# A change to a kernel

A Trainium2 kernel in Tile for eight cores. Each change is traced through the code before it is run; then its result is given, and at the end why.

## The inputs

From the reference program:

~~~python
kernel_name = 'mk_adaln_d1_jaxref_r4_b65933'
~~~

The reference program's inputs, by name, type and shape, before any split over the cores:

~~~text
L0_attn_x: bfloat16 [1, 2048, 512]
L0_attn_Wq: bfloat16 [512, 512]
L0_attn_Wk: bfloat16 [128, 512]
L0_attn_Wv: bfloat16 [128, 512]
L0_attn_Wo: bfloat16 [512, 512]
L0_ffn_router_w: bfloat16 [512, 64]
L0_ffn_router_bias: bfloat16 [64]
L0_ffn_wg: bfloat16 [64, 512, 128]
L0_ffn_wu: bfloat16 [64, 512, 128]
L0_ffn_wd: bfloat16 [64, 128, 512]
L0_ffn_swg: bfloat16 [2, 512, 512]
L0_ffn_swu: bfloat16 [2, 512, 512]
L0_ffn_swd: bfloat16 [2, 512, 512]
L0_c: bfloat16 [1, 512]
L0_wmod: bfloat16 [512, 3072]
~~~

## The kernel

This version passes the check below. Parts that the changes do not touch are left out, as marked.

~~~python
import contextlib
import numpy as np
import ml_dtypes
import concourse.bass as bass
import concourse.tile as tile
from concourse import mybir
BF = mybir.dt.bfloat16
F32 = mybir.dt.float32
F16 = mybir.dt.float16
I32 = mybir.dt.int32
ACT = mybir.ActivationFunctionType
OP = mybir.AluOpType
AX = mybir.AxisListType
NCORE = 8
NEG = -1.0e30
W = 16
X = 8
NX = 8 * X
XU = X
WX = 4
BIG = 1024.0
GROUPS = [list(range(8))]
def input_shard_spec():
    return {}
def _tables():
    bf = ml_dtypes.bfloat16
    p = np.arange(128)
    ident = np.eye(128, dtype=np.float32)
    upper = (p[:, None] < p[None, :]).astype(np.float32) + BIG * ident
    low = np.where(p[:, None] >= p[None, :] + 1, 0.0, NEG)
    diag = np.where(p[:, None] <= p[None, :], 0.0, NEG)
    delta = np.zeros((128, 4, 128), np.float32)
    for g in range(4):
        delta[p % 32 == g, g, :] = 1.0
    delta[p % 32 == 4] = 1.0
    rowadd = np.where(p % 32 == 4, NEG, 0.0)[:, None]
    j = p[None, :]
    mtri = np.concatenate([np.where(j <= p[:, None], 0.0, NEG), np.where(j > p[:, None], 0.0, NEG)], axis=1)
    shared = np.concatenate(
        [ident, upper, low, diag, delta.reshape(128, 512), np.ones((128, 32)), rowadd, mtri],
        axis=1,
    ).astype(bf)
    msink = np.full((8, 128, 2, 128), NEG, np.float32)
    ones = np.zeros((8, 128, 2, 128), np.float32)
    ones[:, p % 32 < 4] = 1.0
    for c in range(8):
        for qt in range(2):
            i = c * 256 + qt * 128 + p
            for s in range(4):
                v = s < i - 255
                for kv in range(4):
                    msink[c, 32 * kv + s, qt, v] = 0.0
    ones[0, p % 32 == 4, 1, :] = 1.0
    pw = np.zeros((8, 128, 8, X), np.float32)
    for c in range(8):
        pw[c, :, c, :] = 8.0 ** np.arange(X)
    keep = np.zeros((8, 128, 2), np.float32)
    keep[1:, :, 0] = 1.0
    keep[0, :, 1] = 1.0
    percore = np.concatenate(
        [msink.reshape(8, 128, 256), ones.reshape(8, 128, 256), keep, pw.reshape(8, 128, NX)],
        axis=2,
    ).astype(bf)
    iw = np.broadcast_to((BIG + np.arange(W))[:, None], (W, 64)).reshape(-1)
# ... lines 65 to 73 left out
def kernel(tc, ins, outs):
# ... lines 75 to 81 left out
    x = ins["L0_attn_x"]
    pid = nc.sync.partition_id()
    own = pid * 256
    mine = pid * 8
    halo = (pid * 256 + 1792) % 2048
    NT = (128 - W) // WX
    with (
        tc.sbuf_pool(name="cst", bufs=1) as cst,
        tc.sbuf_pool(name="wrk", bufs=1) as wrk,
# ... lines 91 to 93 left out
    ):
        att_scope = tc.sbuf_pool(name="att", bufs=1)
        att = att_scope.__enter__()
        def psA(name, dt=F32):
            n = 1024 if dt == F32 else 2048
            return ps.tile([128, n], dt, tag="A", bufs=2, name=name)
        def psB(name, dt=F32):
            n = 512 if dt == F32 else 1024
            return ps.tile([128, n], dt, tag="B", bufs=4, name=name)
        nc.scalar.preload_act_table_set("natural_log_exp_and_others")
        wkr = att.tile([128, 2, 512], BF, name="wkr")
        wqr = att.tile([128, 4, 512], BF, tag="wqr", name="wqr")
        wm = [att.tile([128, 4, 512], BF, name="wm%d" % j) for j in range(6)]
        wmd = ins["L0_wmod"][:, :].rearrange("(p k) n -> p k n", k=4)
        def load_wm(j):
            nc.sync.dma_start(out=wm[j][:], in_=wmd[:, :, j * 512 : (j + 1) * 512])
        xt = wrk.tile([128, 5, 512], BF, tag="xt", name="xt")
        nc.vector.memset(xt[0:32, 4, :], 0.0)
        cT = wrk.tile([128, 4], BF, name="cT")
        nc.scalar.dma_start(out=cT[:], in_=ins["L0_c"][0, :].rearrange("(p k) -> p k", k=4))
        csh = cst.tile([128, 1313], BF, name="csh")
        nc.scalar.dma_start(out=csh[:, 0:128], in_=d_shared[:, 0:128])
        nc.sync.dma_start(out=xt[:, 2:4, :], in_=x[0, bass.ds(own, 256), :].rearrange("(t p) d -> p t d", p=128))
        nc.sync.dma_start(out=xt[:, 0:2, :], in_=x[0, bass.ds(halo, 256), :].rearrange("(t p) d -> p t d", p=128))
        nc.scalar.dma_start(out=xt[0:4, 4, :], in_=x[0, 0:4, :])
        nc.scalar.dma_start(out=wkr[:, 0, :], in_=ins["L0_attn_Wk"][:, :])
        nc.scalar.dma_start(out=wkr[:, 1, :], in_=ins["L0_attn_Wv"][:, :])
        load_wm(0)
        load_wm(1)
        nc.sync.dma_start(out=wqr[:], in_=ins["L0_attn_Wq"][:, :].rearrange("(t p) c -> p t c", p=128))
        ident = csh[:, 0:128]
        upper = csh[:, 128:256]
# ... lines 126 to 130 left out
        cco = cst.tile([128, 514 + NX], BF, name="cco")
        nc.sync.dma_start(out=cco[:], in_=d_core[bass.ds(pid, 1), :, :].rearrange("o p n -> (o p) n"))
        nc.sync.dma_start(out=csh[:, 128:], in_=d_shared[:, 128:])
        msink = cco[:, 0:256].rearrange("p (t n) -> p t n", t=2)
        onesL = cco[:, 256:512].rearrange("p (t n) -> p t n", t=2)
        load_wm(2)
        load_wm(5)
        wor = att.tile([128, 4, 512], BF, name="wor")
        nc.sync.dma_start(out=wor[:], in_=ins["L0_attn_Wo"][:, :].rearrange("(t p) c -> p t c", p=128))
        load_wm(3)
        load_wm(4)
        wd = wrk.tile([128, 8, 512], BF, name="wd")
        nc.sync.dma_start(out=wd[:], in_=ins["L0_ffn_wd"][bass.ds(mine, 8), :, :].rearrange("e f d -> f e d"))
        rwb = wrk.tile([128, 4, 64], BF, name="rwb")
        nc.sync.dma_start(out=rwb[:], in_=ins["L0_ffn_router_w"][:, :].rearrange("(p k) e -> p k e", k=4))
        rbias = cst.tile([128, 64], BF, name="rbias")
        nc.sync.dma_start(out=rbias[:], in_=ins["L0_ffn_router_bias"][None, :].to_broadcast([128, 64]))
        chf = cst.tile([128, 1024 + NX * WX], F16, name="chf")
        nc.sync.dma_start(out=chf[:], in_=d_half[:, :])
        iota_w = chf[:, 0:1024]
        iota_x = chf[:, 1024:]
        ce = cst.tile([64, 64 + NX + NT + 1], F32, name="ce")
        nc.sync.dma_start(out=ce[:], in_=d_e64[:, :])
        blk = ce[:, 0:64]
        xc = ce[:, 64 : 64 + NX]
        thr = ce[:, 64 + NX : 64 + NX + NT]
        elc = ce[:, 64 + NX + NT :]
        swg = wrk.tile([128, 2, 4, 512], BF, tag="swg", name="swg")
        nc.sync.dma_start(out=swg[:], in_=ins["L0_ffn_swg"][:, :, :].rearrange("s (p k) h -> p s k h", k=4))
        swu = wrk.tile([128, 2, 4, 512], BF, tag="swu", name="swu")
        nc.sync.dma_start(out=swu[:], in_=ins["L0_ffn_swu"][:, :, :].rearrange("s (p k) h -> p s k h", k=4))
        wgu = wrk.tile([128, 8, 2, 512], BF, name="wgu")
        for t, wname in enumerate(("L0_ffn_wg", "L0_ffn_wu")):
            nc.sync.dma_start(
                out=wgu[:, :, t, :], in_=ins[wname][bass.ds(mine, 8), :, :].rearrange("e (p k) f -> p e (k f)", k=4)
            )
        swd = wrk.tile([128, 8, 512], BF, name="swd")
        nc.sync.dma_start(out=swd[:], in_=ins["L0_ffn_swd"][:, :, :].rearrange("s (j p) d -> p (s j) d", p=128))
        scopes.enter_context(
            tc.manual_schedule(
                engines={
                    mybir.EngineType.PE,
                    mybir.EngineType.Activation,
                    mybir.EngineType.DVE,
                    mybir.EngineType.Pool,
                }
            )
        )
        mx = [att.tile([128, 128], BF, name="mx%d" % q) for q in range(2)]
        for qt in range(2):
            nc.gpsimd.memset(mx[qt][:], 0.0)
        zero = cst.tile([128, 512], BF, name="zero")
        nc.vector.memset(zero[:], 0.0)
        warm = psA("warm")
        def fill(ap, n):
            for _ in range(n):
                nc.tensor.matmul(ap, lhsT=zero[:, 0:128], rhs=zero[:, 0 : ap.shape[-1]], start=True, stop=True)
        fill(warm[:, 0:512], 13)
        eps = cst.tile([128, 1], F32, name="eps")
        nc.vector.memset(eps[:], 1e-5)
        cf = wrk.tile([128, 4], F32, name="cf")
        nc.vector.tensor_copy(cf[:], cT[:])
        ex = wrk.tile([128, 4], F32, name="ex")
        nc.scalar.activation(ex[:], cf[:], ACT.Exp, scale=-1.0)
        nc.vector.tensor_scalar(out=ex[:], in0=ex[:], scalar1=1.0, scalar2=None, op0=OP.add)
        rc = wrk.tile([128, 4], F32, name="rc")
        nc.vector.reciprocal(rc[:], ex[:])
        sc = wrk.tile([128, 4], F32, name="sc")
        nc.vector.tensor_tensor(out=sc[:], in0=cf[:], in1=rc[:], op=OP.mult)
        shl = wrk.tile([128, 4, 2], BF, name="shl")
        nc.vector.tensor_copy(shl[:, :, 0], sc[:])
        nc.vector.tensor_tensor(out=shl[:, :, 1], in0=sc[:], in1=shl[:, :, 0], op=OP.subtract)
        def mod_mm(pm, n, j, strided):
            for ch in range(4):
                cols = slice(ch, 512, 4) if strided else slice(ch * 128, ch * 128 + 128)
                for k in range(4):
                    nc.tensor.matmul(
                        pm[:, 8 * n + 2 * ch : 8 * n + 2 * ch + 2],
                        lhsT=wm[j][:, k, cols],
                        rhs=shl[:, k, :],
                        start=(k == 0),
                        stop=(k == 3),
                    )
        def mod_sum(pm, n, name):
            r = wrk.tile([128, 4 * n], F32, name=name)
            nc.vector.tensor_reduce(
                out=r[:], in_=pm[:, 0 : 8 * n].rearrange("p (c t) -> p c t", t=2), axis=AX.X, op=OP.add
            )
            return r
        mv1 = wrk.tile([128, 5, 2], F32, name="mv1")
        rs1 = wrk.tile([128, 5], F32, name="rs1")
        xn = att.tile([128, 5, 512], BF, name="xn")
        def ln1_stats(t):
            st = rot.tile([128, 6], F32, name="st1", bufs=4)
            n = 32 if t == 4 else 128
            nc.vector.bn_stats(st[0:n], xt[0:n, t, :])
            nc.vector.bn_aggr(mv1[0:n, t, :], st[0:n])
        def ln1_rstd(a, b):
            lnv = rot.tile([128, 5], F32, name="lnv")
            n = 32 if a == 4 else 128
            nc.scalar.activation(lnv[0:n, a:b], mv1[0:n, a:b, 1], ACT.Ln, bias=eps[0:n])
            nc.scalar.activation(rs1[0:n, a:b], lnv[0:n, a:b], ACT.Exp, scale=-0.5)
        nb1 = wrk.tile([128, 5], F32, name="nb1")
        def ln1_norm_act(t):
            nc.vector.tensor_scalar(
                out=nb1[:, t : t + 1], in0=mv1[:, t, 0:1], scalar1=rs1[:, t : t + 1], scalar2=-1.0, op0=OP.mult, op1=OP.mult
            )
            nc.scalar.activation(xn[:, t, :], xt[:, t, :], ACT.Identity, scale=rs1[:, t : t + 1], bias=nb1[:, t : t + 1])
        def ln1_norm(t, eng):
            n = 32 if t == 4 else 128
            eng.tensor_scalar(
                out=xn[0:n, t, :], in0=xt[0:n, t, :], scalar1=mv1[0:n, t, 0:1], scalar2=rs1[0:n, t : t + 1],
                op0=OP.subtract, op1=OP.mult,
            )
        wqT = att.tile([128, 4, 512], BF, name="wqT")
        hT = att.tile([128, 4, 544], BF, name="hT")
        wkT = att.tile([128, 4, 2, 128], BF, name="wkT")
        def wk_transpose():
            pt = psA("pt_wk", BF)
            for hh in range(2):
                for c in range(4):
                    nc.tensor.transpose(pt[:, hh * 1024 + c * 128 : hh * 1024 + (c + 1) * 128], wkr[:, hh, c:512:4], ident)
            nc.scalar.activation(
                wkT[:].rearrange("p c h n -> p h c n"),
                pt[:].rearrange("p (h n) -> p h n", h=2)[:, :, 0:512].rearrange("p h (c n) -> p h c n", c=4),
                ACT.Copy,
            )
        ph = [psB("pt_h", BF) for c in range(4)]
        def h_transpose(t):
            n = 32 if t == 4 else 128
            for c in range(4):
                nc.tensor.transpose(ph[c][:, t * 128 : t * 128 + n], xn[0:n, t, c:512:4], ident[0:n, 0:n])
# ... lines 263 to 291 left out
        def wqT_copy(c):
            wo_ = wqT[:, c, :].rearrange("p (g v d) -> p g v d", g=4, v=4)
            wi_ = pwq[:, c * 512 : (c + 1) * 512].rearrange("p (v g d) -> p g v d", g=4, v=4)
            if c < 2:
                nc.scalar.activation(wo_, wi_, ACT.Copy)
            else:
                nc.vector.tensor_copy(wo_, wi_)
        ca = wrk.tile([128, 4], F32, name="ca")
        nc.vector.tensor_scalar(out=ca[:], in0=m1[:, 4:8], scalar1=1.0, scalar2=None, op0=OP.add)
        for c in range(4):
            if c % 2 == 0:
                nc.vector.tensor_scalar(
                    out=hT[:, c, :], in0=ph[c][:, 0:544], scalar1=ca[:, c : c + 1], scalar2=m1[:, c : c + 1], op0=OP.mult, op1=OP.add
                )
            else:
# ... lines 307 to 309 left out
        kT = att.tile([128, 544], BF, name="kT")
# ... lines 311 to 315 left out
        k0 = wrk.tile([128, 1], F32, name="k0")
        nc.vector.tensor_tensor(out=k0[:], in0=pk[:, 512:513], in1=cco[:, 513:514], op=OP.mult)
        nc.scalar.activation(kT[:, 256:512], pk[:, 256:512], ACT.Copy)
        keep = wrk.tile([128, 1], F32, name="keep")
        nc.gpsimd.tensor_copy(keep[:], cco[:, 512:513])
        for n0, n1 in ((0, 256), (512, 544)):
            nc.vector.tensor_scalar(out=kT[:, n0:n1], in0=pk[:, n0:n1], scalar1=keep[:], scalar2=k0[:], op0=OP.mult, op1=OP.add)
        qT = att.tile([128, 4, 256], BF, name="qT")
        for g2 in range(2):
# ... lines 325 to 340 left out
        V = att.tile([128, 5, 128], BF, name="V")
# ... lines 342 to 348 left out
        R = [att.tile([128, 512], BF, name="R%d" % q) for q in range(2)]
        pT = [att.tile([128, 3, 4, 512], BF, name="pT%d" % q) for q in range(2)]
        pTs = [att.tile([128, 512], BF, name="pTs%d" % q) for q in range(2)]
        x1 = wrk.tile([128, 2, 512], F32, name="x1")
        def max_unit(qt, u, fill=True):
# ... lines 354 to 356 left out
            def s_mm(c0, c1, k0, start, stop):
                for kk in range(2):
                    r = slice(32 * (2 * k2 + kk), 32 * (2 * k2 + kk) + 32)
                    nc.tensor.matmul(
                        pA[:, kk * 512 + c0 : kk * 512 + c1],
                        lhsT=qT[r, g, base : base + 128],
                        rhs=kT[r, k0 : k0 + c1 - c0],
                        start=start,
                        stop=stop,
                    )
# ... lines 367 to 384 left out
        def max_end(qt, k2):
            pt = psB("pt_m", BF)
            r = slice(64 * k2, 64 * k2 + 64)
            nc.tensor.transpose(pt[r, 0:128], mx[qt][:, r], ident)
            nc.vector.scalar_tensor_tensor(
                out=R[qt][r, :].rearrange("p (g q) -> p g q", g=4),
                in0=pt[r, None, 0:128].to_broadcast([64, 4, 128]),
                scalar=csh[r, 1056:1057],
                in1=delta[r, :].rearrange("p (g q) -> p g q", g=4),
                op0=OP.add,
                op1=OP.mult,
            )
        def exp_unit(qt, u, wide):
# ... lines 398 to 405 left out
            for kk in range(2):
                r = slice(32 * (2 * k2 + kk), 32 * (2 * k2 + kk) + 32)
                nc.tensor.matmul(os[kk], lhsT=kT[r, key : key + 128], rhs=qT[r, :, qt * 128 : (qt + 1) * 128], start=True, stop=False)
            for kk in range(2):
                r = slice(32 * (2 * k2 + kk), 32 * (2 * k2 + kk) + 32)
                nc.tensor.matmul(os[kk], lhsT=onesL[r, var, :], rhs=R[qt][r, :], start=False, stop=True)
            if wide:
# ... lines 413 to 423 left out
        def sink_unit(qt):
            pB = psB("pSs")
            for kv in range(4):
                r = slice(32 * kv, 32 * kv + 32)
                nc.tensor.matmul(
                    pB[r, :], lhsT=kT[r, 512:544], rhs=qT[r, :, qt * 128 : (qt + 1) * 128], start=True, stop=False
                )
            for kv in range(4):
                r = slice(32 * kv, 32 * kv + 32)
                nc.tensor.matmul(pB[r, :], lhsT=onesL[r, 0, 0:32], rhs=R[qt][r, :], start=False, stop=False)
            for kv in range(4):
                r = slice(32 * kv, 32 * kv + 32)
                nc.tensor.matmul(
                    pB[r, :], lhsT=ident[r, r], rhs=msink[r, qt, None, :].to_broadcast([32, 4, 128]), start=False, stop=True
                )
            nc.scalar.activation(pTs[qt][:], pB[:], ACT.Exp)
        YZ = {}
        def yz_alloc(qt):
            YZ[qt] = (psB("pY"), psB("pZ"))
        def yz_unit(qt, kb, first, last):
            pY, pZ = YZ[qt]
            for kv in range(4):
                r = slice(32 * kv, 32 * kv + 32)
                if kb < 3:
                    nc.tensor.matmul(pZ[r, :], lhsT=ones32, rhs=pT[qt][:, kb, kv, :], start=first, stop=last)
                else:
                    nc.tensor.matmul(pZ[r, :], lhsT=ones32[r, :], rhs=pTs[qt][r, :], start=first, stop=last)
            for kv in range(4):
                r = slice(32 * kv, 32 * kv + 32)
                if kb < 3:
                    nc.tensor.matmul(pY[r, :], lhsT=V[:, qt + kb, r], rhs=pT[qt][:, kb, kv, :], start=first, stop=last)
                else:
                    nc.tensor.matmul(pY[r, :], lhsT=V[r, 4, 0:32], rhs=pTs[qt][r, :], start=first, stop=last)
        def att_out(qt):
            pY, pZ = YZ[qt]
            lz = rot.tile([128, 512], F32, name="lz", bufs=1)
            nc.scalar.activation(lz[:], pZ[:], ACT.Ln)
            rec = rot.tile([128, 512], F32, name="rec", bufs=1)
            nc.scalar.activation(rec[:], lz[:], ACT.Exp, scale=-1.0)
            yT = rot.tile([128, 4, 128], BF, name="yT")
            nc.vector.tensor_tensor(out=yT[:].rearrange("p g q -> p (g q)"), in0=pY[:], in1=rec[:], op=OP.mult)
            return yT
        def wo_transpose(g):
            pt = psB("pt_wo", BF)
            for t in range(4):
                nc.tensor.transpose(pt[:, t * 128 : (t + 1) * 128], wop[:, t, g, :], ident)
            nc.scalar.activation(woT[:, g, :], pt[:, 0:512], ACT.Copy)
        def mod_part(pm, n, j, strided, chs):
            for ch in chs:
                cols = slice(ch, 512, 4) if strided else slice(ch * 128, ch * 128 + 128)
                for k in range(4):
                    nc.tensor.matmul(
                        pm[:, 8 * n + 2 * ch : 8 * n + 2 * ch + 2],
                        lhsT=wm[j][:, k, cols],
                        rhs=shl[:, k, :],
                        start=(k == 0),
                        stop=(k == 3),
                    )
# ... lines 482 to 487 left out
        sgn = wrk.tile([128, 4], F32, name="sgn")
        nc.gpsimd.tensor_scalar(out=sgn[:], in0=m2[:], scalar1=0.0, scalar2=-0.5, op0=OP.is_ge, op1=OP.add)
        ab = wrk.tile([128, 4], F32, name="ab")
        nc.gpsimd.tensor_tensor(out=ab[:], in0=m2[:], in1=sgn[:], op=OP.mult)
        nc.gpsimd.tensor_scalar(out=ab[:], in0=ab[:], scalar1=0.125, scalar2=4.0, op0=OP.max, op1=OP.mult)
        gab = wrk.tile([128, 4], F32, name="gab")
        nc.gpsimd.tensor_tensor(out=gab[:], in0=ab[:], in1=sgn[:], op=OP.mult)
        pv4 = psB("pv4")
        for c in range(4):
            for kv in range(4):
                r = slice(32 * kv, 32 * kv + 32)
                nc.tensor.matmul(pv4[r, 0:32], lhsT=hT[:, c, 512:544], rhs=wkT[:, c, 1, r], start=(c == 0), stop=(c == 3))
        nc.scalar.activation(V[:, 4, 0:32], pv4[:, 0:32], ACT.Copy)
        woT = wrk.tile([128, 4, 512], BF, tag="woT", name="woT")
        wop = att.tile([128, 4, 4, 128], BF, tag="wqr", name="wop")
# ... lines 503 to 509 left out
        elh = wrk.tile([64, 1], F16, name="elh")
        nc.gpsimd.tensor_copy(elh[:], elc)
        one64 = wrk.tile([64, 1], F16, name="one64")
        nc.gpsimd.memset(one64[:], 1.0)
        identf = cst.tile([128, 128], F32, name="identf")
        nc.gpsimd.tensor_copy(identf[:], ident)
        rwf = wrk.tile([128, 4, 64], F32, name="rwf")
# ... lines 517 to 520 left out
        def gb_mm(k):
            for i in range(2):
                nc.tensor.matmul(
                    pgb[:], lhsT=shl[:, k, i : i + 1].to_broadcast([128, 128]), rhs=wm[5][:, k, :],
                    start=(k == 0 and i == 0), stop=(k == 3 and i == 1),
                )
# ... lines 527 to 537 left out
        gb = wrk.tile([128, 512], F32, name="gb")
        gbs = rot.tile([128, 512], F32, tag="rec", bufs=1, name="gbs")
        nc.vector.tensor_scalar(out=gbs[:], in0=pgb[:], scalar1=0.0, scalar2=-0.5, op0=OP.is_ge, op1=OP.add)
        nc.vector.tensor_tensor(out=gb[:], in0=pgb[:], in1=gbs[:], op=OP.mult)
        exp_unit(0, 2, False)
# ... lines 543 to 558 left out
        cb_ = wrk.tile([128, 4], F32, name="cb_")
        nc.vector.tensor_scalar(out=cb_[:], in0=m3[:, 4:8], scalar1=1.0, scalar2=None, op0=OP.add)
        sbh = wrk.tile([128, 4, 2], BF, name="sbh")
        nc.vector.tensor_copy(sbh[:, :, 0], sb_)
        nc.vector.tensor_tensor(out=sbh[:, :, 1], in0=sb_, in1=sbh[:, :, 0], op=OP.subtract)
        rwm = wrk.tile([128, 4, 64], F32, name="rwm")
# ... lines 565 to 590 left out
        sbw = wrk.tile([128, 64], F32, name="sbw")
        nc.vector.tensor_copy(sbw[:], psbw[:, 0:64])
        def wd_scale(i):
            nc.vector.scalar_tensor_tensor(out=wd[:, i, :], in0=wd[:, i, :], scalar=4.0, in1=gb[:], op0=OP.mult, op1=OP.mult)
        mv2 = wrk.tile([128, 2, 2], F32, name="mv2")
        xn2 = wrk.tile([128, 2, 512], F32, tag="xn2", name="xn2")
        xn2b = wrk.tile([128, 2, 512], BF, name="xn2b")
        h2f = wrk.tile([128, 2, 512], F32, tag="h2f", name="h2f")
        h2b = wrk.tile([128, 4, 256], BF, name="h2b")
        lg = wrk.tile([128, 2, 64], F32, name="lg")
        t8 = wrk.tile([128, 2, 8], F32, name="t8")
        sel = wrk.tile([128, 2, 64], BF, name="sel")
        comb = wrk.tile([128, 2, 64], BF, name="comb")
        rk = wrk.tile([128, 2, 64], F16, name="rk")
        O = wrk.tile([128, 2, 1024], BF, tag="O", name="O")
        rkTb = wrk.tile([64, 2, 128], F32, name="rkTb")
        cnt = wrk.tile([64, 2], BF, name="cnt")
        cnta = wrk.tile([64, 8, 2], BF, name="cnta")
        def wo_x1(qt, yT):
            pO = psB("pO")
            for g in range(4):
                nc.tensor.matmul(pO[:], lhsT=yT[:, g, :], rhs=woT[:, g, :], start=(g == 0), stop=(g == 3))
            nc.vector.tensor_tensor(out=x1[:, qt, :], in0=pO[:], in1=xt[:, 2 + qt, :], op=OP.add)
        def ln2(h):
            st = rot.tile([128, 6], F32, name="st2")
            nc.vector.bn_stats(st[:], x1[:, h, :])
            nc.vector.bn_aggr(mv2[:, h, :], st[:])
            lnv = rot.tile([128, 1], F32, name="lnv2")
            nc.scalar.activation(lnv[:], mv2[:, h, 1:2], ACT.Ln, bias=eps[:])
            rs = rot.tile([128, 1], F32, name="rs2")
            nc.scalar.activation(rs[:], lnv[:], ACT.Exp, scale=-0.5)
            nc.vector.tensor_scalar(
                out=xn2[:, h, :], in0=x1[:, h, :], scalar1=mv2[:, h, 0:1], scalar2=rs[:], op0=OP.subtract, op1=OP.mult
            )
            (nc.gpsimd if h == 0 else nc.vector).tensor_copy(xn2b[:, h, :], xn2[:, h, :])
        def h2_transpose(h):
            pt = psB("pt_h2")
            for c in range(4):
                nc.tensor.transpose(pt[:, c * 128 : (c + 1) * 128], xn2[:, h, c:512:4], identf[:])
            nc.scalar.activation(h2f[:, h, 0:256], pt[:, 0:256], ACT.Copy)
            nc.vector.tensor_copy(h2f[:, h, 256:512], pt[:, 256:512])
            for c in range(4):
                nc.gpsimd.tensor_scalar(
                    out=h2b[:, c, h * 128 : (h + 1) * 128], in0=h2f[:, h, c * 128 : (c + 1) * 128],
                    scalar1=cb_[:, c : c + 1], scalar2=sb_[:, c : c + 1], op0=OP.mult, op1=OP.add,
                )
        nms = {}
        def router_a(h):
            pl = psB("pl")
            for c in range(4):
                nc.tensor.matmul(pl[:, 0:64], lhsT=h2f[:, h, c * 128 : (c + 1) * 128], rhs=rwm[:, c, :], start=(c == 0), stop=(c == 3))
            nc.vector.tensor_tensor(out=lg[:, h, :], in0=pl[:, 0:64], in1=sbw[:], op=OP.add)
            lb = rot.tile([128, 64], F32, name="lb")
            nc.vector.tensor_tensor(out=lb[:], in0=lg[:, h, :], in1=rbias[:], op=OP.add)
            nc.vector.max(t8[:, h, :], lb[:])
            nm = rot.tile([128, 1], F32, name="nm")
            nms[h] = nm
            nc.vector.tensor_scalar(out=sel[:, h, :], in0=lb[:], scalar1=t8[:, h, 3:4], scalar2=None, op0=OP.is_ge)
            nc.vector.tensor_reduce(out=nm[:], in_=lg[:, h, :], axis=AX.X, op=OP.max, negate=True)
# ... lines 650 to 663 left out
        def weights(h):
            nm = nms[h]
            ee = rot.tile([128, 64], F32, name="ee")
            nc.scalar.activation(ee[:], lg[:, h, :], ACT.Exp, bias=nm[:])
            ew = rot.tile([128, 64], F32, name="ew")
            ss = rot.tile([128, 1], F32, name="ss")
            nc.vector.scalar_tensor_tensor(
                out=ew[:], in0=ee[:], scalar=1.0, in1=sel[:, h, :], op0=OP.mult, op1=OP.mult, accum_out=ss[:]
            )
            rr = rot.tile([128, 1], F32, name="rr")
            nc.vector.reciprocal(rr[:], ss[:])
            nc.vector.tensor_scalar(out=comb[:, h, :], in0=ew[:], scalar1=rr[:], scalar2=None, op0=OP.mult)
# ... lines 676 to 695 left out
        XR = [moe.tile([128, 8, 2, 4, W * 4], BF, name="XR%d" % i) for i in range(2)]
        XRx = moe.tile([128, 8, 2, 4, WX * X], BF, name="XRx")
        XS = [moe.tile([128, 8, 2, 4, W * 4], BF, tag="XS%d" % i, name="XS%d" % i) for i in range(2)]
        XSx = moe.tile([128, 8, 2, 4, WX * X], BF, tag="XSx", name="XSx")
        YR = [moe.tile([128, 8, 512], BF, name="YR%d" % i) for i in range(2)]
        YRx = moe.tile([128, X // 2, 512], BF, name="YRx")
        out_scope = tc.collective(
            replica_groups=GROUPS, shared_outs=[XR[0][:], XR[1][:], XRx[:], cnta[:]], sems=6
        )
        cc = out_scope.__enter__()
        def xchg(slot, dst, src, **kw):
            inc = cc.remote_dma_broadcast_einops(dst, src, remote_sem=cc.sems[slot], **kw)
            cc.wait_inc(cc.sems[slot], inc, acquire=[dst])
        asT = wrk.tile([128, 8, 256], BF, name="asT")
        sh0 = [psA("psh0"), psA("psh1")]
        def shared0_mm(s, jj):
            for t, wt in enumerate((swg, swu)):
                for ch in range(4):
                    nc.tensor.matmul(
                        sh0[s][:, t * 512 + jj * 128 : t * 512 + (jj + 1) * 128], lhsT=wt[:, s, ch, jj * 128 : (jj + 1) * 128],
                        rhs=h2b[:, ch, 0:128], start=(ch == 0), stop=(ch == 3),
                    )
        def shared0_act(s):
            sg = rot.tile([128, 512], BF, name="sgs0", bufs=1)
            nc.scalar.activation(sg[:], sh0[s][:, 0:512], ACT.Silu)
            nc.vector.tensor_tensor(
                out=asT[:, 4 * s : 4 * s + 4, 0:128], in0=sh0[s][:, 512:1024].rearrange("p (j n) -> p j n", j=4),
                in1=sg[:].rearrange("p (j n) -> p j n", j=4), op=OP.mult,
            )
        def shared_up(h, j):
            s, jj = j // 4, j % 4
            t = slice(h * 128, h * 128 + 128)
            pg = psB("psh")
            for ch in range(4):
                nc.tensor.matmul(
                    pg[:, 0:128], lhsT=swg[:, s, ch, jj * 128 : (jj + 1) * 128], rhs=h2b[:, ch, t], start=(ch == 0), stop=(ch == 3)
                )
            for ch in range(4):
                nc.tensor.matmul(
                    pg[:, 128:256], lhsT=swu[:, s, ch, jj * 128 : (jj + 1) * 128], rhs=h2b[:, ch, t], start=(ch == 0), stop=(ch == 3)
                )
            sg = rot.tile([128, 128], BF, name="sgs", bufs=3)
            nc.scalar.activation(sg[:], pg[:, 0:128], ACT.Silu)
            nc.vector.tensor_tensor(out=asT[:, j, t], in0=pg[:, 128:256], in1=sg[:], op=OP.mult)
        def evac_mod(dst, src, ch, act):
            if act:
                nc.scalar.activation(dst, src, ACT.Identity, scale=cb_[:, ch : ch + 1], bias=sb_[:, ch : ch + 1])
            else:
                nc.vector.tensor_scalar(
                    out=dst, in0=src, scalar1=cb_[:, ch : ch + 1], scalar2=sb_[:, ch : ch + 1], op0=OP.mult, op1=OP.add
                )
        def dispatch(half, h):
            Ov = O[:, h, :].rearrange("p (w c e) -> p w c e", w=W, c=8)[:, :, :, 4 * half : 4 * half + 4]
            for ch in range(4):
                pd = psB("pd")
                nc.tensor.matmul(pd[:], lhsT=xn2b[:, h, ch:512:4], rhs=Ov, start=True, stop=True)
                evac_mod(
                    XS[half][:, :, h, ch, :].rearrange("p c (w e) -> p w c e", w=W),
                    pd[:].rearrange("p (w c e) -> p w c e", w=W, c=8),
                    ch,
                    ch < 3 if h == 0 else ch % 2 == 0,
                )
        def send(half, h):
            xchg(
                2 * h + half,
                XR[half][:, :, h].rearrange("p r c n -> p r (c n)"),
                XS[half][:, :, h].rearrange("p r c n -> p r (c n)"),
                rearrange="R p S f -> S p R f",
            )
# ... lines 765 to 773 left out
        send(0, 0)
        router_a(1)
        dispatch(1, 0)
        router_b(1)
        send(1, 0)
        xchg(4, cnta[:], cnt[:], repeat="R p f -> S p R f")
        weights(0)
        weights(1)
        nc.scalar.preload_act_table_set("silu_and_others")
        for jj in range(4):
            shared0_mm(1, jj)
        shared0_mm(0, 3)
        dispatch(0, 1)
        send(0, 1)
        dispatch(1, 1)
        send(1, 1)
        PT = moe.tile([128, 2, 8, 128], BF, name="PT")
        PTx = moe.tile([128, 2, X // 2, 128], BF, name="PTx")
        Ow = moe.tile([128, 2, 8, 128], BF, name="Ow")
        OwX = moe.tile([128, 2, X // 2, 128], BF, name="OwX")
        nc.gpsimd.memset(OwX[:], 0.0)
        def spread(h):
            nc.gpsimd.tensor_tensor(
                out=Ow[:, h, :, :].rearrange("p e (c w) -> p w c e", c=8),
                in0=O[:, h, :].rearrange("p (w c e) -> p w c e", w=W, c=8),
                in1=comb[:, h, None, :].to_broadcast([128, W, 64]).rearrange("p w (c e) -> p w c e", c=8),
                op=OP.mult,
            )
        spread(0)
        pc = psB("pt_c", BF)
        for h in range(2):
            nc.tensor.transpose(pc[0:64, h * 128 : (h + 1) * 128], comb[:, h, :], ident)
        shared_up(1, 0)
        mxc = wrk.tile([64, 1], F32, name="mxc")
        nc.vector.tensor_reduce(out=mxc[:], in_=cnta[:].rearrange("p r h -> p (r h)"), axis=AX.X, op=OP.max)
        gj = wrk.tile([64, NT], F32, name="gj")
        ge = wrk.tile([64, 1], F32, name="ge")
        nc.vector.tensor_scalar(out=gj[:], in0=thr, scalar1=mxc[:], scalar2=0.0, op0=OP.is_lt, op1=OP.add, accum_out=ge[:])
        combT = wrk.tile([64, 256], F16, name="combT")
        nc.vector.tensor_copy(combT[:], pc[0:64, 0:256])
        shared_up(1, 1)
        pX = psB("pX0")
        nc.tensor.matmul(pX[0:64, 0:1], lhsT=blk, rhs=ge[:], start=True, stop=True)
        x0 = wrk.tile([64, 3], F32, name="x0")
        nc.vector.tensor_copy(x0[:, 0:1], pX[0:64, 0:1])
        nc.vector.tensor_tensor(out=x0[:, 1:2], in0=x0[:, 0:1], in1=ge[:], op=OP.add)
        nc.vector.tensor_scalar(
            out=x0[:, 2:3], in0=x0[:, 0:1], scalar1=float(WX), scalar2=float(1 - W - BIG), op0=OP.mult, op1=OP.add
        )
        ovf = wrk.tile([64, 1], F16, name="ovf")
        nc.vector.tensor_scalar(out=ovf[:], in0=x0[:, 1:2], scalar1=float(XU), scalar2=None, op0=OP.is_gt)
        Sa = wrk.tile([64, NX], F32, name="Sa")
        nc.vector.tensor_scalar(out=Sa[:], in0=xc, scalar1=x0[:, 0:1], scalar2=None, op0=OP.is_ge)
        S = wrk.tile([64, NX], F16, name="S")
        nc.vector.scalar_tensor_tensor(out=S[:], in0=xc, scalar=x0[:, 1:2], in1=Sa[:], op0=OP.is_lt, op1=OP.mult)
        rkT = wrk.tile([64, 256], F16, name="rkT")
        nc.vector.tensor_scalar(out=rkT[:], in0=rkTb[:].rearrange("p h t -> p (h t)"), scalar1=x0[:, 2:3], scalar2=None, op0=OP.add)
        shared0_act(0)
        shared0_act(1)
        shared_up(1, 2)
        shared_up(1, 3)
        Ox = wrk.tile([128, 2, NX * WX], BF, name="Ox")
        R2 = wrk.tile([128, 2, NX], F16, name="R2")
        Wx = wrk.tile([128, 2, NX], BF, name="Wx")
        elw = wrk.tile([1, NX], F32, name="elw")
        elp = wrk.tile([1, 1], F32, name="elp")
        eli = wrk.tile([1, 1], I32, name="eli")
        pr2 = psB("pr2")
        for h in range(2):
            nc.tensor.matmul(pr2[:, h * NX : (h + 1) * NX], lhsT=rkT[:, h * 128 : (h + 1) * 128], rhs=S[:], start=True, stop=True)
        for h in range(2):
            nc.tensor.matmul(pr2[:, (2 + h) * NX : (3 + h) * NX], lhsT=combT[:, h * 128 : (h + 1) * 128], rhs=S[:], start=True, stop=True)
        nc.tensor.matmul(pr2[0:1, 4 * NX : 5 * NX], lhsT=elh[:], rhs=S[:], start=True, stop=True)
        nc.tensor.matmul(pr2[0:1, 5 * NX : 5 * NX + 1], lhsT=ovf[:], rhs=one64[:], start=True, stop=True)
        nc.vector.tensor_copy(R2[:].rearrange("p h n -> p (h n)"), pr2[:, 0 : 2 * NX])
        for h in range(2):
            nc.vector.tensor_tensor(
                out=Ox[:, h, :].rearrange("p (w n) -> p w n", w=WX),
                in0=R2[:, h, None, :].to_broadcast([128, WX, NX]),
                in1=iota_x.rearrange("p (w n) -> p w n", w=WX),
                op=OP.is_equal,
            )
        nc.vector.tensor_copy(Wx[:].rearrange("p h n -> p (h n)"), pr2[:, 2 * NX : 4 * NX])
        nc.vector.scalar_tensor_tensor(
            out=elw[:], in0=pr2[0:1, 4 * NX : 5 * NX], scalar=1.0, in1=cco[0:1, 514:], op0=OP.mult, op1=OP.mult, accum_out=elp[:]
        )
        nc.vector.tensor_copy(eli[:], elp[:])
        flg = wrk.tile([1, 1], I32, name="flg")
        nc.vector.tensor_copy(flg[:], pr2[0:1, 5 * NX : 5 * NX + 1])
        shared_up(1, 4)
        shared_up(1, 5)
        for h in range(2):
            for ch in range(4):
                pd = psB("pdx")
                nc.tensor.matmul(pd[:, 0 : NX * WX], lhsT=xn2b[:, h, ch:512:4], rhs=Ox[:, h, :], start=True, stop=True)
                evac_mod(
                    XSx[:, :, h, ch, :].rearrange("p c (w e) -> p w c e", w=WX),
                    pd[:, 0 : NX * WX].rearrange("p (w c e) -> p w c e", w=WX, c=8),
                    ch,
                    ch % 2 == 0,
                )
        xchg(5, XRx[:].rearrange("p r h c n -> p r (h c n)"), XSx[:].rearrange("p r h c n -> p r (h c n)"), rearrange="R p S f -> S p R f")
        for i in range(5, 8):
            wd_scale(i)
        spread(1)
        out_scope.__exit__(None, None, None)
        for h in range(2):
            for q in range(2):
                ov = OwX[:, h, :, :].rearrange("p x (q c t w) -> p q w c x t", q=2, c=8, t=2)[:, q, :, :, :, h]
                nc.gpsimd.tensor_tensor(
                    out=ov,
                    in0=Ox[:, h, :].rearrange("p (w c x q) -> p q w c x", w=WX, c=8, q=2)[:, q],
                    in1=Wx[:, h, None, :].to_broadcast([128, WX, NX]).rearrange("p w (c x q) -> p q w c x", c=8, q=2)[:, q],
                    op=OP.mult,
                )
        shared_up(1, 6)
        shared_up(1, 7)
        gw = [wrk.tile([128, 2, 1024], BF, tag=t, name="gw_" + t) for t in ("woT", "xn2", "h2f", "O")]
        gd = [wrk.tile([128, 5, 512], BF, tag="xt", name="gd0"), moe.tile([128, 4, 512], BF, tag="XSx", name="gd1")]
        wordv = nc.vector.value_load(eli[0:1, 0:1], min_val=0, max_val=8**X - 1)
        wordp = nc.gpsimd.value_load(eli[0:1, 0:1], min_val=0, max_val=8**X - 1)
        def granule_weights(xx):
            ev = (wordv >> (3 * xx)) & 7
            nc.vector.tensor_copy(gw[xx // 2][:, xx % 2, :], wgu[:, bass.ds(ev, 1), :, :].rearrange("p o t n -> p (o t n)"))
        for xx in range(X):
            ep = (wordp >> (3 * xx)) & 7
            nc.gpsimd.tensor_copy(gd[xx // 4][:, xx % 4, :], wd[:, bass.ds(ep, 1), :].rearrange("p o n -> p (o n)"))
        def pt_b(h):
            pt = psB("pt_o", BF)
            for e in range(8):
                nc.tensor.transpose(pt[:, e * 128 : (e + 1) * 128], Ow[:, h, e, :], ident)
            nc.scalar.activation(PT[:, h, :, :].rearrange("p e t -> p (e t)"), pt[:], ACT.Copy)
        def pt_c(h):
            ptx = psB("pt_ox", BF)
            for xx in range(X // 2):
                nc.tensor.transpose(ptx[:, xx * 128 : (xx + 1) * 128], OwX[:, h, xx, :], ident)
            nc.scalar.activation(PTx[:, h, :, :].rearrange("p e t -> p (e t)"), ptx[:, 0 : X // 2 * 128], ACT.Copy)
        fina = [
            wrk.tile([128, 8, 512], BF, tag="swg", name="fina0"),
            wrk.tile([128, 8, 512], BF, tag="swu", name="fina1"),
        ]
        cc = scopes.enter_context(
            tc.collective(
                replica_groups=GROUPS, shared_outs=[YR[0][:], YR[1][:], YRx[:], fina[0][:], fina[1][:]], sems=5
            )
        )
        YS = [moe.tile([128, 8, 512], BF, tag="XS%d" % i, name="YS%d" % i) for i in range(2)]
        YSx = moe.tile([64, 2, X // 2, 512], BF, name="YSx")
        acts = {}
        def expert_up(u):
            if u < 8:
                half, e4, e = u // 4, u % 4, u
                xv = XR[half][:].rearrange("p r h c (w e) -> p c e (r h) w", e=4)
                pg = psB("pge")
                for ch in range(4):
                    nc.tensor.matmul(pg[:, 0:256], lhsT=wgu[:, e, 0, ch * 128 : (ch + 1) * 128], rhs=xv[:, ch, e4], start=(ch == 0), stop=(ch == 3))
                for ch in range(4):
                    nc.tensor.matmul(pg[:, 256:512], lhsT=wgu[:, e, 1, ch * 128 : (ch + 1) * 128], rhs=xv[:, ch, e4], start=(ch == 0), stop=(ch == 3))
                sg = rot.tile([128, 256], BF, name="sge", bufs=3)
                nc.scalar.activation(sg[:], pg[:, 0:256], ACT.Silu)
                ae = rot.tile([128, 2, 8 * W], BF, name="ae", bufs=3)
                nc.vector.tensor_tensor(
                    out=ae[:].rearrange("p h (r w) -> p r h w", r=8),
                    in0=pg[:, 256:512].rearrange("p (r h w) -> p r h w", r=8, h=2),
                    in1=sg[:].rearrange("p (r h w) -> p r h w", r=8, h=2),
                    op=OP.mult,
                )
                acts[u] = (ae, None)
            else:
                pg = psB("pgx")
                n = 16 * WX
                for q in range(2):
                    xx = 2 * (u - 8) + q
                    xv = XRx[:].rearrange("p r h c (w e) -> p c e (r h) w", e=X)
                    for t in range(2):
                        o = pg[:, (2 * t + q) * n : (2 * t + q + 1) * n]
                        for ch in range(4):
                            c0 = t * 512 + ch * 128
                            nc.tensor.matmul(o, lhsT=gw[xx // 2][:, xx % 2, c0 : c0 + 128], rhs=xv[:, ch, xx], start=(ch == 0), stop=(ch == 3))
                sg = rot.tile([128, 2 * n], BF, name="sgx", bufs=3)
                nc.scalar.activation(sg[:], pg[:, 0 : 2 * n], ACT.Silu)
                ax = rot.tile([128, 2 * n], BF, name="ax", bufs=3)
                nc.vector.tensor_tensor(out=ax[:], in0=pg[:, 2 * n : 4 * n], in1=sg[:], op=OP.mult)
                acts[u] = (ax, None)
        def expert_down(u):
            a, ev = acts.pop(u)
            py = psA("py")
            if u < 8:
                half, e4 = u // 4, u % 4
                for h in range(2):
                    nc.tensor.matmul(py[:, h * 512 : (h + 1) * 512], lhsT=a[:, h, :], rhs=wd[:, u, :], start=True, stop=True)
                nc.scalar.activation(YS[half][:, e4, :], py[:, 0:512], ACT.Copy)
                nc.vector.tensor_copy(YS[half][:, 4 + e4, :], py[:, 512:1024])
            else:
                n = 16 * WX
                for q in range(2):
                    nc.tensor.matmul(
                        py[0:n, q * 512 : (q + 1) * 512], lhsT=a[:, q * n : (q + 1) * n], rhs=gd[(2 * (u - 8) + q) // 4][:, (2 * (u - 8) + q) % 4, :], start=True, stop=True
                    )
                nc.scalar.activation(YSx[:, 0, u - 8, :], py[0:n, 0:512], ACT.Copy)
                nc.vector.tensor_copy(YSx[:, 1, u - 8, :], py[0:n, 512:1024])
        xs = wrk.tile([128, 2, 512], F32, name="xs")
        def shared_down(h):
            pO = psB("pshd")
            for j in range(8):
                nc.tensor.matmul(pO[:], lhsT=asT[:, j, h * 128 : (h + 1) * 128], rhs=swd[:, j, :], start=(j == 0), stop=(j == 7))
            tmp = rot.tile([128, 512], F32, name="shtmp", bufs=1)
            nc.vector.scalar_tensor_tensor(out=tmp[:], in0=pO[:], scalar=4.0, in1=gb[:], op0=OP.mult, op1=OP.mult)
            nc.vector.tensor_tensor(out=xs[:, h, :], in0=tmp[:], in1=x1[:, h, :], op=OP.add)
        back = "R (S w) x d -> S (R w) x d"
        NU = 8 + X // 2
        expert_up(0)
        expert_up(1)
        for u in range(NU):
# ... lines 988 to 996 left out
            if u == 4:
                pt_b(1)
            if u == 5:
                pt_c(0)
            if u == 6:
                pt_c(1)
            if u == 3:
                xchg(0, YR[0][:], YS[0][:], rearrange=back)
            if u == 7:
                xchg(1, YR[1][:], YS[1][:], rearrange=back)
        for q in range(2):
            xchg(2, YRx[64 * q : 64 * q + 64], YSx[:, q], rearrange=back)
        flag = nc.values_load(flg[0:1, 0:1], min_val=0, max_val=64)
        fw = moe.tile([128, 4096], BF, tag="XR0", name="fw")
        fF = moe.tile([128, 2, 1024], F32, tag="XR1", name="fF")
        left = wrk.tile([64, 256], BF, name="left")
        fcl = wrk.tile([128, 2, 64], F32, name="fcl")
        with tc.If(flag > 0):
            nc.vector.scalar_tensor_tensor(
                out=left[:], in0=rkTb[:].rearrange("p h t -> p (h t)"), scalar=BIG + W - 0.5, in1=combT[:], op0=OP.is_ge, op1=OP.mult
            )
            nc.vector.scalar_tensor_tensor(
                out=left[:], in0=rkT[:], scalar=XU * WX + 0.5, in1=left[:], op0=OP.is_ge, op1=OP.mult
            )
            pl_ = psB("pt_left", BF)
            for h in range(2):
                nc.tensor.transpose(pl_[:, h * 64 : (h + 1) * 64], left[:, h * 128 : (h + 1) * 128], ident[0:64, 0:64])
            nc.vector.tensor_copy(fcl[:].rearrange("p h e -> p (h e)"), pl_[:, 0:128])
            nc.vector.memset(fF[:, :, 0:512], 0.0)
            with tc.For_i(0, 64, 1) as ie:
                fg = fw[:, 0:512].rearrange("p (k f) -> p k f", k=4)
                fu = fw[:, 512:1024].rearrange("p (k f) -> p k f", k=4)
                fd = fw[:, 1024:1536]
                nc.sync.dma_start(out=fg, in_=ins["L0_ffn_wg"][bass.ds(ie, 1), :, :].rearrange("e (p k) f -> p (e k) f", k=4))
                nc.sync.dma_start(out=fu, in_=ins["L0_ffn_wu"][bass.ds(ie, 1), :, :].rearrange("e (p k) f -> p (e k) f", k=4))
                nc.sync.dma_start(out=fd, in_=ins["L0_ffn_wd"][bass.ds(ie, 1), :, :].rearrange("e f d -> f (e d)"))
                pg = psB("pgf")
                for t, wt in enumerate((fg, fu)):
                    for ch in range(4):
                        nc.tensor.matmul(
                            pg[:, t * 256 : (t + 1) * 256], lhsT=wt[:, ch, :], rhs=h2b[:, ch, :], start=(ch == 0), stop=(ch == 3)
                        )
                sg = rot.tile([128, 256], BF, name="sge", bufs=3)
                nc.scalar.activation(sg[:], pg[:, 0:256], ACT.Silu)
                af = rot.tile([128, 2, 8 * W], BF, name="ae", bufs=3)
                nc.vector.tensor_tensor(out=af[:].rearrange("p h n -> p (h n)"), in0=pg[:, 256:512], in1=sg[:], op=OP.mult)
                for h in range(2):
                    pyf = psB("pyf")
                    nc.tensor.matmul(pyf[:], lhsT=af[:, h, :], rhs=fd, start=True, stop=True)
                    nc.vector.scalar_tensor_tensor(
                        out=fF[:, h, 0:512], in0=pyf[:], scalar=fcl[:, h, bass.ds(ie, 1)], in1=fF[:, h, 0:512], op0=OP.mult, op1=OP.add
                    )
            for h in range(2):
                nc.vector.scalar_tensor_tensor(out=fF[:, h, 0:512], in0=fF[:, h, 0:512], scalar=4.0, in1=gb[:], op0=OP.mult, op1=OP.mult)
                nc.vector.tensor_tensor(out=xs[:, h, :], in0=xs[:, h, :], in1=fF[:, h, 0:512], op=OP.add)
        fin = wrk.tile([128, 2, 512], BF, name="fin")
        for h in range(2):
            pf = psB("pf%d" % h)
            for e in range(8):
                nc.tensor.matmul(pf[:], lhsT=PT[:, h, e, :], rhs=YR[e // 4][:, h * 4 + e % 4, :], start=(e == 0), stop=False)
            for xx in range(X // 2):
                nc.tensor.matmul(pf[:], lhsT=PTx[:, h, xx, :], rhs=YRx[:, xx, :], start=False, stop=(xx == X // 2 - 1))
            nc.vector.tensor_tensor(out=fin[:, h, :], in0=pf[:], in1=xs[:, h, :], op=OP.add)
            xchg(3 + h, fina[h][:], fin[:, h, :], repeat="R p f -> S p R f")
            ov = out[0, :, :].rearrange("(r t p) d -> t p r d", r=8, p=128)[h]
            nc.sync.dma_start(out=ov, in_=fina[h][:])
~~~

## The check

Each version is built for the chip and then run in the instruction-level simulator with its race detector on. The run must end, and the outputs must be finite and agree with the reference within bounds. A version can fail by a data race, a semaphore race, a deadlock, NaN or inf, wrong values, a read of memory that it has not written, or a refusal by the build. The simulator fills memory that was never written with NaN and refuses most reads of bytes that still belong to an earlier tile. Tile gives a tile its slot at its first write; tiles of one tag take their slots in the order in which the code first writes them, while other ready work may be reordered; a deadlock over slots is found when the kernel is built. The race detector takes semaphore waits and drains, with what follows from them, as order. Queue order serves between TensorE's matmuls and transposes, except in the row-tile case below; on another engine it does not order a compute instruction's write after an earlier compute instruction's read, whatever the distance. It also counts as data races, when nothing orders them, two engines on one PSUM bank and 32-partition quadrant, reads included; two matmuls from different row tiles of one tiling mode into one bank and quadrant; and two Pool instructions in which different Q7 cores both read or both write the same 16 partitions, the cores being counted from each operand's start partition. A wait on an engine's compute instruction covers its earlier compute instructions. Most reads of SBUF or PSUM bytes last written under another tensor's name are refused, padding included.

## Change 1, to the kernel above

~~~diff
--- before.py
+++ after.py
@@ -4,6 +4,7 @@
 import concourse.bass as bass
 import concourse.tile as tile
 from concourse import mybir
+from concourse.libnrt import PhysicalAddress, get_dma_mask_from_physical, logical_to_physical_core_id
 BF = mybir.dt.bfloat16
 F32 = mybir.dt.float32
 F16 = mybir.dt.float16
@@ -828,10 +829,7 @@
         nc.vector.scalar_tensor_tensor(out=S[:], in0=xc, scalar=x0[:, 1:2], in1=Sa[:], op0=OP.is_lt, op1=OP.mult)
         rkT = wrk.tile([64, 256], F16, name="rkT")
         nc.vector.tensor_scalar(out=rkT[:], in0=rkTb[:].rearrange("p h t -> p (h t)"), scalar1=x0[:, 2:3], scalar2=None, op0=OP.add)
-        shared0_act(0)
-        shared0_act(1)
         shared_up(1, 2)
-        shared_up(1, 3)
         Ox = wrk.tile([128, 2, NX * WX], BF, name="Ox")
         R2 = wrk.tile([128, 2, NX], F16, name="R2")
         Wx = wrk.tile([128, 2, NX], BF, name="Wx")
@@ -860,8 +858,9 @@
         nc.vector.tensor_copy(eli[:], elp[:])
         flg = wrk.tile([1, 1], I32, name="flg")
         nc.vector.tensor_copy(flg[:], pr2[0:1, 5 * NX : 5 * NX + 1])
-        shared_up(1, 4)
-        shared_up(1, 5)
+        shared0_act(0)
+        shared0_act(1)
+        shared_up(1, 3)
         for h in range(2):
             for ch in range(4):
                 pd = psB("pdx")
@@ -886,8 +885,8 @@
                     in1=Wx[:, h, None, :].to_broadcast([128, WX, NX]).rearrange("p w (c x q) -> p q w c x", c=8, q=2)[:, q],
                     op=OP.mult,
                 )
-        shared_up(1, 6)
-        shared_up(1, 7)
+        for j in range(4, 8):
+            shared_up(1, j)
         gw = [wrk.tile([128, 2, 1024], BF, tag=t, name="gw_" + t) for t in ("woT", "xn2", "h2f", "O")]
         gd = [wrk.tile([128, 5, 512], BF, tag="xt", name="gd0"), moe.tile([128, 4, 512], BF, tag="XSx", name="gd1")]
         wordv = nc.vector.value_load(eli[0:1, 0:1], min_val=0, max_val=8**X - 1)
@@ -909,12 +908,12 @@
                 nc.tensor.transpose(ptx[:, xx * 128 : (xx + 1) * 128], OwX[:, h, xx, :], ident)
             nc.scalar.activation(PTx[:, h, :, :].rearrange("p e t -> p (e t)"), ptx[:, 0 : X // 2 * 128], ACT.Copy)
         fina = [
-            wrk.tile([128, 8, 512], BF, tag="swg", name="fina0"),
-            wrk.tile([128, 8, 512], BF, tag="swu", name="fina1"),
+            wrk.tile([128, 2, 8, 256], BF, tag="swg", name="fina0"),
+            wrk.tile([128, 2, 8, 256], BF, tag="swu", name="fina1"),
         ]
         cc = scopes.enter_context(
             tc.collective(
-                replica_groups=GROUPS, shared_outs=[YR[0][:], YR[1][:], YRx[:], fina[0][:], fina[1][:]], sems=5
+                replica_groups=GROUPS, shared_outs=[YR[0][:], YR[1][:], YRx[:], fina[0][:], fina[1][:]], sems=7
             )
         )
         YS = [moe.tile([128, 8, 512], BF, tag="XS%d" % i, name="YS%d" % i) for i in range(2)]
@@ -1051,12 +1050,30 @@
                 nc.vector.tensor_tensor(out=xs[:, h, :], in0=xs[:, h, :], in1=fF[:, h, 0:512], op=OP.add)
         fin = wrk.tile([128, 2, 512], BF, name="fin")
         for h in range(2):
-            pf = psB("pf%d" % h)
-            for e in range(8):
-                nc.tensor.matmul(pf[:], lhsT=PT[:, h, e, :], rhs=YR[e // 4][:, h * 4 + e % 4, :], start=(e == 0), stop=False)
-            for xx in range(X // 2):
-                nc.tensor.matmul(pf[:], lhsT=PTx[:, h, xx, :], rhs=YRx[:, xx, :], start=False, stop=(xx == X // 2 - 1))
-            nc.vector.tensor_tensor(out=fin[:, h, :], in0=pf[:], in1=xs[:, h, :], op=OP.add)
-            xchg(3 + h, fina[h][:], fin[:, h, :], repeat="R p f -> S p R f")
-            ov = out[0, :, :].rearrange("(r t p) d -> t p r d", r=8, p=128)[h]
-            nc.sync.dma_start(out=ov, in_=fina[h][:])
+            for c in range(2):
+                d = slice(c * 256, (c + 1) * 256)
+                pf = psB("pf")
+                for e in range(8):
+                    nc.tensor.matmul(pf[:, 0:256], lhsT=PT[:, h, e, :], rhs=YR[e // 4][:, h * 4 + e % 4, d], start=(e == 0), stop=False)
+                for xx in range(X // 2):
+                    nc.tensor.matmul(pf[:, 0:256], lhsT=PTx[:, h, xx, :], rhs=YRx[:, xx, d], start=False, stop=(xx == X // 2 - 1))
+                nc.vector.tensor_tensor(out=fin[:, h, d], in0=pf[:, 0:256], in1=xs[:, h, d], op=OP.add)
+        for arm in tc.SwitchCoreId([mybir.EngineType.Pool]):
+            rank = arm.logical % 8
+            first = arm.logical - rank
+            phys = [logical_to_physical_core_id(first + r, arm.node_id_4, trn_type="TRN2") for r in range(8)]
+            root = PhysicalAddress.from_phys(phys[0])
+            masks = [get_dma_mask_from_physical(p, phys[0]) for p in phys]
+            for h in range(2):
+                for c in range(2):
+                    slot = cc.sems[3 + 2 * h + c]
+                    cc.remote_dma(
+                        fina[h][:, c, rank, :], fin[:, h, c * 256 : (c + 1) * 256], remote_sem=slot,
+                        pid=root.pnc, routing_id=root.rid, dma_engine_mask=masks[rank],
+                    )
+                    if rank == 0:
+                        cc.wait_inc(slot, sum(bin(m).count("1") for m in masks), acquire=[fina[h][:, c]])
+        for h in range(2):
+            for c in range(2):
+                ov = out[0, :, c * 256 : (c + 1) * 256].rearrange("(r t p) d -> t p r d", r=8, p=128)[h]
+                nc.sync.dma_start(out=ov, in_=fina[h][:, c])
~~~

### Trace

1. Hunks in the diff's order.
   - Import: three names from `concourse.libnrt`.
   - `shared0_act(0)`, `shared0_act(1)` and `shared_up(1, 3)` move below the `flg` copy (`sh0` in PSUM tag A, `asT`, `sgs0`, `sgs`).
   - `shared_up(1, 4..7)` are grouped after the `OwX` products (tag B).
   - `fina` changes shape to `[128, 2, 8, 256]`, under tags `swg` and `swu`.
   - The second collective goes from `sems=5` to `sems=7`.
   - The final product is split into two column halves, `pf[:, 0:256]`.
   - Two broadcasts become four `cc.remote_dma` calls per core inside `tc.SwitchCoreId`, all towards one root; `wait_inc` runs for `rank == 0` only.
   - Four stores of `fina[h][:, c]` to `out` follow the switch.

2. Moved `shared0_act`. `sh0 = [psA("psh0"), psA("psh1")]` takes both buffers of tag A. Does another A tile get its first write before the moved reads? The next `psA` is `py` in `expert_down`, which comes after `expert_up(0)`. The printed code between has only `psB` tiles, so the two slots are free by the time of the first `py`. No cycle arises there.

3. Writers of `sh0`. `shared0_mm(1, 0..3)` and `shared0_mm(0, 3)` are printed before `dispatch(0, 1)`; the calls for s=0, jj=0..2 would lie in left-out lines, which the diff does not touch. The readers only move later, so the writes still precede them.

4. `asT` coverage. `shared0_act(s)` writes `asT[:, 4s:4s+4, 0:128]` for s=0,1. `shared_up(1, j)` writes column `j`, tokens 128:256. The calls are now j=0, 1, 2, 3, then `range(4, 8)`: all eight, each once. `shared_down` appears only after these calls, so the j=0..7 sums still find every column written.

5. Tag B around the grouped calls. `shared_up(1, 4)` to `(1, 7)` allocate four `psh` tiles in turn on four buffers. Each is read by one Silu and one multiply emitted in the same call, so each buffer is released without needing a later one. `sgs` has three buffers; the fourth call waits for the first multiply, which is already queued on DVE. That is delay only.

6. Sizes. Old `fina` per partition: 8*512*2 = 8192 bytes. New: 2*8*256*2 = 8192. `swg` is 2*4*512*2 = 8192. There is no growth.

7. Split product. For h=0, c=0, `d` is 0:256. Eight matmuls of `PT` against `YR[e // 4][:, h*4 + e % 4, d]`, then four of `PTx` against `YRx[:, xx, d]`, accumulate in `pf[:, 0:256]`: 1024 bytes of a 2 KiB bank. `start` is at e=0 and `stop` at xx=3. For c=1 a fresh `pf` takes another slot. Do two groups clear each other's bits? The Trainium skill's PSUM page says that a first matmul clears its whole bank over the written quadrants, but each `pf` has its own bank. The last trip, h=1, c=1, `d`=256:512, writes `fin[:, 1, 256:512]`. All 1024 `fin` columns are written.

8. Semaphore slots. `xchg` uses slots 0, 1 and 2; the new slot `3 + 2h + c` gives 3, 4, 5, 6. That is seven in all, matching `sems=7`, with one piece per slot in 3 to 6. The root waits for `sum(bin(m).count("1") for m in masks)`, one count per engine bit of each of the eight senders. Whether `remote_dma` increments exactly that way is not printed; the formula is consistent with the masks passed. The Trainium skill does not say.

9. Where the pieces land. `rank = arm.logical % 8`, `first = arm.logical - rank`, and `root` is built from `phys[0]`. For core 0: destination `fina[h][:, c, 0, :]` at `root.pnc`, its own memory. For core 3: `fina[h][:, c, 3, :]`, again at `root.pnc`. For core 7: slice 7 at the root. So on the root each `fina[h][:, c]` gets slices 0 to 7, complete. The shapes agree: `[128, 256]` on both sides.

10. Who writes `fina` on cores 1 to 7? The removed line was `xchg(3 + h, fina[h][:], fin[:, h, :], repeat="R p f -> S p R f")`, whose `remote_dma_broadcast_einops` delivered every core's rows to every core and whose `wait_inc` acquired them there. The replacement names one receiver. The printed code has no other write to `fina`: no memset, no local copy. On seven cores it receives zero bytes. A builder that sees the symbolic destination as written changes nothing in that core's memory.

11. Who reads it there? The loop after the switch is outside `arm` and outside `if rank == 0`:
    `nc.sync.dma_start(out=ov, in_=fina[h][:, c])`.
    It is issued on every core, four times. On core 3, h=0, c=0, the source is 128 partitions by 2048 elements, or 4096 bytes per partition, at the tag `swg` slot. The last write there was the load of `swg[:]` from `L0_ffn_swg`, under the name `swg`. For h=1 the same holds with `swu`. Does an `acquire` close it? `wait_inc(..., acquire=[fina[h][:, c]])` is only in the root's arm, and an acquire moves no data.

12. Could this be harmless because only the root's `out` is compared? The comparison would decide wrong values; the check also refuses most reads of bytes last written under another tensor's name, and such a read occurs on the non-root cores whichever output is compared. The check describes a run of the eight-core kernel, so those stores execute.

13. Root side. Each store needs the Pool wait for its slot. `acquire` names the exact slice that is stored, so Tile has a dependency from Pool to the sync queue. Reuse of `swg` and `swu` on the root against remote arrivals rests on the collective's entry, whose body is not printed; `fina` is still listed in `shared_outs`. No fault is established there.

14. Operands of `remote_dma`. The source `fin` is BF in SBUF and the destination is SBUF, so no PSUM is involved. The Pool engine issues it after DVE's add, an order that Tile tracks. Legality of `SwitchCoreId` under `manual_schedule` rests on the builder and is not shown; a refusal would come before any run, but nothing printed points to one.

15. Weighing. The moved blocks, PSUM groups, sizes and slot indices close. What remains is that seven cores store `fina` without anyone having written it, while its bytes still belong to `swg` and `swu`; this holds on every schedule. The old data is finite, so without the ownership rule it would show as wrong output on those cores, but the refused read comes first. The forecast is a read of another tile's data at the first final store on a non-root core; the remaining doubt is how the builder and simulator treat a shared output on a core that receives nothing.

Verdict before the run: it reads memory that it has not written, or goes out of bounds (chance of passing: 21 in 100).

### Result

The version read memory that it had not written, or went out of bounds.

~~~text
concourse.bass_interp.WorkerFailure: Worker process crashed during simulation: 2 (exit code 1), 3 (exit code 1), 4 (exit code 1), 5 (exit code 1), 6 (exit code 1), 7 (exit code 1), 8 (exit code 1)
Worker 2 raised RuntimeError: Attempt to read data for sbuf tensor fina0_1503 (id: 167) accessed memory that's potentially conflicting with
- swg_153 (line 159, id: 24)
(The other workers' errors are in this exception's `raised`, and on stderr.)
~~~

## Trying a fix

Step 11 found this fault. `fina0_1503` is `fina[0]`, and `swg_153` is the earlier tile under tag `swg`. Workers 2 to 8 are the seven cores that receive no piece. The repair must confine the stores to the arm that announces the arrivals.

~~~diff
--- before.py
+++ after.py
@@ -1074,6 +1074,7 @@
                     if rank == 0:
                         cc.wait_inc(slot, sum(bin(m).count("1") for m in masks), acquire=[fina[h][:, c]])
-        for h in range(2):
-            for c in range(2):
-                ov = out[0, :, c * 256 : (c + 1) * 256].rearrange("(r t p) d -> t p r d", r=8, p=128)[h]
-                nc.sync.dma_start(out=ov, in_=fina[h][:, c])
+            if rank == 0:
+                for h in range(2):
+                    for c in range(2):
+                        ov = out[0, :, c * 256 : (c + 1) * 256].rearrange("(r t p) d -> t p r d", r=8, p=128)[h]
+                        nc.gpsimd.dma_start(out=ov, in_=fina[h][:, c])
~~~

Only rank 0 reads `fina`, each piece after its slot's count. The stores go on Pool because the switch names only that engine, and they follow all four sends, so no send waits behind a store. The new risks are that the other seven cores leave `out` unwritten, which fails if their outputs are compared, and that the builder may object to Pool DMAs in an arm. The mask count is also untested. Chance of passing: 66 in 100.

The patched version passed the check.

The run confirms the build of Pool stores in the arm and, in the simulator, their counts; it does not show what uses the other cores' `out`, now unwritten, and nothing was run on a chip. The patch cures the fault and keeps the gather. It gives up the sync queue for these stores, so a waiting store holds later Pool work. "must confine the stores to the arm" is too strong: by the rule, another root-only condition around them, or filling `fina` on every core as before the change, would also remove the refused read.

## Why change 1 failed

The rule comes from the check: most reads of SBUF or PSUM bytes last written under another tensor's name are refused. Before the change the two `xchg(3 + h, fina[h][:], ...)` broadcasts filled `fina` on every core, which made the unconditional stores legal.

On a chip (not run) a non-root core would, by the code, store stale weights into its own `out`; whether that harms depends on whether those outputs are used, which is not printed.

The trace in hindsight. The forecast was right, and by the real cause. Steps 10, 11 and 12 decided it, and they hold. The message confirms the pair of `fina0` with `swg`; the pair with `swu` is not in the text shown.

Step 13 is false in a detail that the verdict did not rest on. It speaks of a Pool wait and of a dependency from Pool to the sync queue. By default `cc.wait_inc` runs nothing on Pool: it declares the count, and each later store that reads the acquired slice waits for that count itself.

The result settles step 14's doubt: the build accepted the switch and the run reached the stores. The patched version leaves the increment formula of step 8 and the root's slot reuse of step 13 as they were, so neither failed the check. It also leaves `out` unwritten on seven cores and passes, so the outputs that the check compared did not need those stores. Step 3 rested partly on left-out lines.

To carry over. When a broadcast to all cores becomes a send to one root, check every later read of the receive buffer on the other cores: a store left outside the root's condition reads whatever the tag's slot held before.
